# Layer of channel attention, latent attention and two LoRA-expert feed-forward passes

A Trainium2 kernel in raw Bass, and a series of changes to it. Each change is traced through the code, then its result is given.

The kernel keeps the token matrix `x` in SBUF and runs channel attention, a feed-forward pass, latent attention and a second feed-forward pass over it, with a layer norm (`ln`) before each. Every engine has its own instruction stream, and only explicit semaphores order the streams against each other. In `ffn`, the shapes give `NB` = 4 token blocks and `FT` = 4 hidden tiles: the tensor engine forms two experts' products in PSUM (`hidden`), the scalar engine writes a Relu to `r0`, and the vector engine combines it with `r1` into `r` (`mix_experts`). The tensor engine then accumulates `down` in bank `YB`, and `add_result` adds that bank to `x`. The semaphore `s_r` starts with a credit and rises by one per `mix_experts`; it both announces an `r` tile and releases the PSUM banks and `r0` slots.

## The inputs

The reference program's inputs, by name, type and shape:

~~~text
L0_attn_a_x: float32 [1, 2048, 128]
L0_attn_a_Wq: float32 [128, 128]
L0_attn_a_Wk: float32 [128, 128]
L0_attn_a_Wv: float32 [128, 128]
L0_attn_a_Wo: float32 [128, 128]
L0_attn_b_Wq: float32 [256, 128]
L0_attn_b_Wkv_down: float32 [64, 128]
L0_attn_b_Wk_up: float32 [256, 64]
L0_attn_b_Wv_up: float32 [256, 64]
L0_attn_b_Wo: float32 [128, 256]
L0_ffn_wi_w: float32 [512, 128]
L0_ffn_wo_w: float32 [128, 512]
L0_ffn_lora_As: float32 [8, 16, 128]
L0_ffn_lora_Bs: float32 [8, 512, 16]
L0_ffn_top_k_indices: int32 [2]
L0_ffn_top_k_values: float32 [2]
~~~

## The kernel

This version passes the check below.

~~~python
import numpy as np
import concourse.bass as bass
from concourse import mybir
from contextlib import ExitStack
def build(nc, x_in, a_wqT, a_wkT, a_wv, a_woT, b_wqT, b_wdT, b_wkT, b_wvT, b_woT,
          wiT, woT, lora_a, lora_bT, top_idx, top_val, row_expert, out):
    f32, f16, i32 = mybir.dt.float32, mybir.dt.float16, mybir.dt.int32
    ALU, ACT, AX = mybir.AluOpType, mybir.ActivationFunctionType, mybir.AxisListType.X
    ds = bass.ds
    P = 128
    N, D = x_in.shape
    TT = N // P
    BK = 512
    TB = BK // P
    NB = TT // TB
    EPS = 1e-5
    A_HEADS = 16
    AD = D // A_HEADS
    H, HD, LR = 8, 32, b_wdT.shape[1]
    HPG = 4
    HG = 2
    SCALE = float(HD) ** -0.5
    QC = 256
    NCH = N // QC
    QT = QC // P
    KB = N // P
    KP = KB // 2
    SK = 3 * HD
    STACK_DMAS = 16 * 4 * HPG, 16 * 6 * HPG
    MROW = 16 * 2
    SR = SK + 2
    U = 8
    KQ = KP // 2
    NM, NE = 4, 2
    F = wiT.shape[1]
    FT = F // P
    E2 = 2
    OF_FFN = 1, 3
    ER = lora_a.shape[0]
    ctx = ExitStack()
    with ctx:
        def sb(name, shape, dt=f32):
            return ctx.enter_context(nc.sbuf_tensor(name, shape, dt))
        def sem(name):
            return ctx.enter_context(nc.semaphore(name))
        x = sb("x", [P, TT, D])
        awq, awk, awv, awo = (sb(n, [P, D]) for n in ("awq", "awk", "awv", "awo"))
        bwq, bwd, bwk = sb("bwq", [P, H * HD]), sb("bwd", [P, LR]), sb("bwk", [LR, H * HD])
        bwv, bwo = sb("bwv", [LR, H * HD]), sb("bwo", [P, HG, D])
        wi, wo = sb("wi", [P, F]), sb("wo", [P, FT, D])
        la, lb = sb("la", [ER, D]), sb("lb", [ER, F])
        idx_i, rowx = sb("idx_i", [ER, E2], i32), sb("rowx", [ER, 1])
        tv = sb("tv", [P, E2])
        ident, zero16 = sb("ident", [P, P]), sb("zero16", [P, BK], f16)
        ones = sb("ones", [P, HD])
        idx_f, pick = sb("idx_f", [ER, E2]), sb("pick", [ER, E2])
        lbx = sb("lbx", [ER, E2, F])
        weff = sb("weff", [P, E2, F])
        wh, wl = sb("wh", [P, E2, F], f16), sb("wl", [P, E2, F], f16)
        stats, mean = sb("stats", [P, TT, 6]), sb("mean", [P, TT])
        std, rstd = sb("std", [P, TT]), sb("rstd", [P, TT])
        diff, shift = sb("diff", [P, TT]), sb("shift", [P, TT])
        wide = sb("wide", [P, 2, N])
        h = wide[:, 0, :].rearrange("p (t d) -> p t d", d=D)
        hT = wide[:, 1, :]
        hTh, hTl = (hT.bitcast(f16)[:, n * N:(n + 1) * N] for n in range(2))
        cmat, t1, zs = sb("cmat", [P, D]), sb("t1", [P, D]), sb("zs", [P, D])
        zmax, zsum, zrec = sb("zmax", [P, 1]), sb("zsum", [P, 1]), sb("zrec", [P, 1])
        ze, zn = sb("ze", [P, D]), sb("zn", [P, D])
        ntm, mix = sb("ntm", [P, D]), sb("mix", [P, D])
        work = sb("work", [P, (FT + 4) * BK])
        banks = work[:, :].rearrange("p (t n) -> p t n", n=BK)
        r, r0, r1 = banks[:, 0:FT, :], banks[:, FT:FT + 2, :], banks[:, FT + 2:FT + 4, :]
        latT = sb("latT", [LR, N])
        high, low = sb("high", [P, 2 * HG, N], f16), sb("low", [P, 2 * HG, N], f16)
        Qs, Ks = sb("Qs", [P, NCH, H, QC], f16), sb("Ks", [P, H, N], f16)
        V = sb("V", [P, KB, H * HD])
        vst = sb("vst", [P, HG, 2, P])
        prob = [half.rearrange("p (k h q) -> p k h q", k=2, q=QC)
                for half in (high[:, :, :].bitcast(f32).rearrange("p s n -> p (s n)"), work[:, :])]
        pair = low[:, :, :].bitcast(f32).rearrange("p s (h q) -> p (s h) q", q=QC).rearrange("p (k h) q -> p k h q", k=2)
        mpart, mcol = sb("mpart", [P, H, U]), sb("mcol", [P, H * QT])
        mh, ml = sb("mh", [H * QT, P], f16), sb("ml", [H * QT, P], f16)
        oraw, osum, orec = sb("oraw", [P, BK]), sb("osum", [P, BK]), sb("orec", [P, BK])
        lst = oraw[0:LR, 0:2 * P]
        oT = wide
        ps = ctx.enter_context(nc.psum_tensor("ps", [P, 8, BK], f32))
        MB0, EB0, OB, SB = 0, NM, NM + NE, NM + NE + 1
        VB = OB
        HB0, YB = 4, 0
        s_in = [sem(f"s_in{b}") for b in range(NB)]
        s_wa, s_wf, s_wb, s_out = (sem(n) for n in ("s_wa", "s_wf", "s_wb", "s_out"))
        s_gp, s_dv, s_shift = sem("s_gp"), sem("s_dv"), sem("s_shift")
        s_const, s_pick, s_weffp, s_weff = sem("s_const"), sem("s_pick"), sem("s_weffp"), sem("s_weff")
        s_st, s_ve = sem("s_st"), sem("s_ve")
        s_std, s_h, s_tr, s_hT = sem("s_std"), sem("s_h"), sem("s_tr"), sem("s_hT")
        s_hTh, s_wh, s_wsplit = sem("s_hTh"), sem("s_wh"), sem("s_wsplit")
        s_ap, s_az, s_am = sem("s_ap"), sem("s_az"), sem("s_am")
        s_ze, s_mask = sem("s_ze"), sem("s_mask")
        s_mixp, s_x1 = sem("s_mixp"), sem("s_x1")
        s_hid, s_r0, s_r1, s_r, s_dn, s_xf = (sem(n) for n in ("s_hid", "s_r0", "s_r1", "s_r", "s_dn", "s_xf"))
        s_lat, s_latc, s_qk, s_hi, s_lo, s_lst, s_vp, s_vc = (sem(n) for n in ("s_lat", "s_latc", "s_qk", "s_hi", "s_lo", "s_lst", "s_vp", "s_vc"))
        s_stack, s_lows, s_ones = [sem(f"s_stack{g}") for g in range(HG)], sem("s_lows"), sem("s_ones")
        s_sm, s_maxed, s_mcol, s_mT, s_mneg, s_mrow = (sem(n) for n in ("s_sm", "s_maxed", "s_mcol", "s_mT", "s_mneg", "s_mrow"))
        s_se, s_p, s_pv, s_vst = (sem(n) for n in ("s_se", "s_p", "s_pv", "s_vst"))
        s_pair = [sem(f"s_pair{g}") for g in range(HG)]
        s_quad, s_sum = [sem(f"s_quad{g}") for g in range(HG)], [sem(f"s_sum{g}") for g in range(HG)]
        s_oraw, s_osum, s_orec, s_oT = (sem(n) for n in ("s_oraw", "s_osum", "s_orec", "s_oT"))
        s_norm = sem("s_norm")
        s_wop, s_x3 = sem("s_wop"), sem("s_x3")
        block = ctx.enter_context(nc.Block())
        K_HIGH, K_LOW, Q_HIGH, Q_LOW = (0, 2), 1, (0, 1), 2
        def stack_of(n, row, hd):
            rows = slice(row * HD, (row + 1) * HD)
            return Qs[rows, :, hd, :] if n else Ks[rows, hd, :]
        def sum_of_pair(engine, q, odd, g):
            engine.wait_ge(s_p, q * 2 * U + (odd * U + NE + 4 * g + 4))
            hs = slice(g * HPG, (g + 1) * HPG)
            engine.tensor_tensor(pair[:, odd, hs, :], prob[odd][:, 0, hs, :], prob[odd][:, 1, hs, :],
                                 ALU.add).then_inc(s_pair[g], 1)
        def sum_of_four(engine, q, g):
            engine.wait_ge(s_pair[g], q * 2 + 4)
            hs = slice(g * HPG, (g + 1) * HPG)
            engine.tensor_tensor(pair[:, 1, hs, :], pair[:, 0, hs, :], pair[:, 1, hs, :], ALU.add).then_inc(s_quad[g], 1)
        nat = lambda t: t.rearrange("(t p) d -> p t d", p=P)
        @block.sync
        def _(sp):
            for b in range(NB):
                sp.dma_start(x[:, b * TB:(b + 1) * TB, :], nat(x_in)[:, b * TB:(b + 1) * TB, :]).then_inc(s_in[b], 16)
            for dst, src in ((awk, a_wkT), (awq, a_wqT), (awv, a_wv), (awo, a_woT)):
                sp.dma_start(dst[:, :], src).then_inc(s_wa, 16)
            for dst, src in ((bwq, b_wqT), (bwd, b_wdT), (bwk, b_wkT), (bwv, b_wvT)):
                sp.dma_start(dst[:, :], src).then_inc(s_wb, 16)
            sp.dma_start(bwo[:, :, :], b_woT.rearrange("(g p) d -> p g d", p=P)).then_inc(s_wb, 16)
            for g in range(HG):
                for n, (stack, rows) in enumerate(((Ks, K_HIGH), (Qs, Q_HIGH))):
                    slot = 2 * g + n
                    sp.wait_ge(s_hi, NB * (slot + 1))
                    for hh in range(HPG):
                        for row in rows:
                            dst = stack_of(n, row, HPG * g + hh)
                            src = high[hh * HD:(hh + 1) * HD, slot, :]
                            if n:
                                src = src.rearrange("r (c q) -> r c q", q=QC)
                            sp.dma_start(dst, src).then_inc(s_stack[g], 16)
            for n in range(2):
                slot = 2 + n
                sp.wait_ge(s_lo, NB * (slot + 1))
                for hh in range(HPG):
                    src = low[hh * HD:(hh + 1) * HD, slot, :]
                    if n:
                        src = src.rearrange("r (c q) -> r c q", q=QC)
                    sp.dma_start(stack_of(n, Q_LOW if n else K_LOW, HPG + hh), src).then_inc(s_stack[1], 16)
            def max_rows(chunk):
                sp.wait_ge(s_mneg, 2 * chunk + 2)
                for row, part in ((SK, mh), (SK + 1, ml)):
                    dst = Qs[row:row + 1, ds(chunk, 1), :, :].rearrange("o c h q -> o (c h q)")
                    sp.dma_start(dst, part[:, :]).then_inc(s_mrow, 16)
            max_rows(0)
            with sp.Fori(0, NCH - 1) as c:
                max_rows(c + 1)
            for b in range(NB):
                sp.wait_ge(s_xf, NB + b + 2)
                sp.dma_start(nat(out)[:, b * TB:(b + 1) * TB, :], x[:, b * TB:(b + 1) * TB, :]).then_inc(s_out, 16)
            sp.wait_ge(s_out, 16 * NB)
        @block.gpsimd
        def _(gp):
            gp.memset(ident[:, :], 0.0).then_inc(s_gp, 1)
            gp.wait_ge(s_gp, 1)
            gp.affine_select(out=ident[:, :], in_=ident[:, :], compare_op=ALU.not_equal, fill=1.0,
                             base=0, pattern=[[-1, P]], channel_multiplier=1).then_inc(s_const, 1)
            gp.memset(ones[:, :], 1.0).then_inc(s_const, 1)
            gp.memset(zero16[:, :], 0.0).then_inc(s_const, 1)
            gp.wait_ge(s_const, 3)
            gp.memset(Ks[SK:SR, :, :], 1.0).then_inc(s_ones, 1)
            gp.wait_ge(s_ones, 1)
            gp.wait_ge(s_az, 3)
            blocks = zs[:, :].rearrange("p (b j) -> p b j", j=AD)
            gp.affine_select(out=blocks, in_=blocks, compare_op=ALU.is_ge, fill=-1e30, base=0,
                             pattern=[[-AD, A_HEADS], [0, AD]], channel_multiplier=1).then_inc(s_gp, 1)
            gp.wait_ge(s_gp, 2)
            gp.affine_select(out=blocks, in_=blocks, compare_op=ALU.is_ge, fill=-1e30, base=AD - 1,
                             pattern=[[AD, A_HEADS], [0, AD]], channel_multiplier=-1).then_inc(s_mask, 1)
            gp.wait_ge(s_weff, E2)
            gp.tensor_copy(wh[:, :, :], weff[:, :, :]).then_inc(s_wh, 1)
            gp.wait_ge(s_wh, 1)
            gp.tensor_tensor(wl[:, :, :], weff[:, :, :], wh[:, :, :], ALU.subtract).then_inc(s_wsplit, 1)
            gp.wait_ge(s_lows, 2)
            gp.wait_ge(s_stack[1], STACK_DMAS[1])
            for g in range(HG):
                gp.sem_inc(s_pair[g], 2)
                gp.sem_inc(s_quad[g], 1)
            def of_both(q):
                gp.wait_ge(s_quad[0], q + 1)
                sum_of_pair(gp, q, 0, 0)
                gp.wait_ge(s_quad[1], q + 1)
                sum_of_pair(gp, q, 0, 1)
                gp.wait_ge(s_sum[0], q + 1)
                sum_of_pair(gp, q, 1, 0)
                gp.wait_ge(s_sum[1], q + 1)
                sum_of_pair(gp, q, 1, 1)
                sum_of_four(gp, q, 0)
            with gp.Fori(0, (NCH - 1) * KQ) as q:
                of_both(q)
            with gp.Fori((NCH - 1) * KQ, NCH * KQ) as q:
                gp.wait_ge(s_quad[0], q + 1)
                sum_of_pair(gp, q, 0, 0)
                gp.wait_ge(s_sum[0], q + 1)
                sum_of_pair(gp, q, 1, 0)
                sum_of_four(gp, q, 0)
        @block.scalar
        def _(act):
            for dst, src in ((la, lora_a), (lb, lora_bT), (wi, wiT)):
                act.dma_start(dst[:, :], src).then_inc(s_wf, 16)
            act.dma_start(wo[:, :, :], woT.rearrange("(t p) d -> p t d", p=P)).then_inc(s_wf, 16)
            act.dma_start(rowx[:, :], row_expert).then_inc(s_wf, 16)
            act.dma_start(idx_i[:, :], top_idx.partition_broadcast(ER)).then_inc(s_wf, 16)
            act.dma_start(tv[:, :], top_val.partition_broadcast(P)).then_inc(s_wf, 16)
            def ln(k):
                act.wait_ge(s_ve, k + 1)
                act.activation(std[:, :], std[:, :], ACT.Sqrt).then_inc(s_std, 1)
                act.wait_ge(s_shift, k + 1)
                for t in range(TT // 2, TT):
                    act.activation(h[:, t, :], x[:, t, :], ACT.Identity, bias=shift[:, t:t + 1],
                                   scale=rstd[:, t:t + 1]).then_inc(s_norm, 1)
                if k in OF_FFN:
                    for b in range(NB):
                        act.wait_ge(s_tr, NB * k + b + 1)
                        act.copy(hTh[:, b * BK:(b + 1) * BK], ps[:, b, :]).then_inc(s_hTh, 1)
                    return
                for b in range(NB // 2, NB):
                    act.wait_ge(s_tr, NB * k + b + 1)
                    act.wait_ge(s_hT, NB * k + b)
                    act.copy(hT[:, b * BK:(b + 1) * BK], ps[:, b, :]).then_inc(s_hT, 1)
            def ffn(k):
                with act.Fori(0, NB) as c:
                    for ft in range(FT):
                        act.wait_ge(s_hid, c * FT + (k * NB * FT + ft + 1))
                        act.wait_ge(s_r, c * FT + (k * NB * FT + ft + 1))
                        act.activation(r0[:, ft % 2, :], ps[:, HB0 + 2 * (ft % 2), :], ACT.Relu).then_inc(s_r0, 1)
            ln(0)
            act.wait_ge(s_am, 1)
            act.activation(ze[:, :], zs[:, :], ACT.Exp, bias=zmax[:, :], accum_out=zsum[:, :]).then_inc(s_ze, 1)
            ln(1)
            ffn(0)
            ln(2)
            for b in range(NB):
                act.wait_ge(s_lat, b + 1)
                act.copy(latT[:, b * BK:(b + 1) * BK], ps[0:LR, 4 + b, :]).then_inc(s_latc, 1)
            for n in range(2 * HG * NB):
                act.wait_ge(s_qk, n + 1)
                act.copy(high[:, n // NB, (n % NB) * BK:(n % NB + 1) * BK], ps[:, n % 4, :]).then_inc(s_hi, 1)
            with act.Fori(0, KP) as n:
                act.wait_ge(s_vp, n + 1)
                act.copy(lst, latT[:, ds(n * 2 * P, 2 * P)]).then_inc(s_lst, 1)
                act.wait_ge(s_vp, n + 2)
                act.copy(V[:, ds(n * 2, 2), :].rearrange("p a b -> p (a b)"), ps[:, VB, :]).then_inc(s_vc, 1)
            act.sem_inc(s_p, NE)
            act.preload_act_table(ACT.Exp)
            def exponentials(chunk, p, odd, between={}):
                n = chunk * KP + p
                for u in range(U):
                    g, k, hp = u // 4, (u // 2) % 2, u % 2
                    if u % 4 == 0:
                        act.wait_ge(s_pair[g], n + 1)
                    if u % 2 == 0:
                        act.wait_ge(s_pv, n * 4 + (2 * g + k + 1))
                    if u % 4 == 2:
                        act.wait_ge(s_pv, n * 4 + (2 * g + 6))
                        act.copy(vst[:, g, :, :], V[:, ds(p * 2, 2), g * P:(g + 1) * P]).then_inc(s_vst, 1)
                    act.wait_ge(s_se, n * U + (u + 1))
                    hs = slice(HPG * g + 2 * hp, HPG * g + 2 * hp + 2)
                    act.activation(prob[odd][:, k, hs, :].rearrange("p a b -> p (a b)"), ps[:, EB0 + u % NE, :],
                                   ACT.Exp, scale=SCALE).then_inc(s_p, 1)
                    if u in between:
                        between[u]()
            def take_values(chunk):
                act.wait_ge(s_pv, chunk * KP * 4 + (KP * 4 + 8))
                act.wait_ge(s_oT, chunk * HG + HG)
                act.copy(oraw[:, :], ps[:, OB, :]).then_inc(s_oraw, 1)
            def take_sums(chunk):
                for g in range(HG):
                    act.wait_ge(s_sum[g], chunk * KQ + (KQ + 1))
                act.wait_ge(s_orec, chunk * U + 1)
                act.copy(osum[:, :], ps[:, SB, :]).then_inc(s_osum, 1)
            def chunk_of(c):
                with act.Fori(0, KQ - 1) as i:
                    exponentials(c, i * 2 + 1, 1)
                    exponentials(c, i * 2 + 2, 0)
                exponentials(c, KP - 1, 1)
            exponentials(0, 0, 0)
            with act.Fori(0, NCH - 1) as c:
                chunk_of(c)
                exponentials(c + 1, 0, 0, {2: lambda: take_values(c), 7: lambda: take_sums(c)})
            chunk_of(NCH - 1)
            take_sums(NCH - 1)
            take_values(NCH - 1)
            ln(3)
            ffn(1)
        @block.vector
        def _(dve):
            chain = [0]
            def link(ins):
                chain[0] += 1
                ins.then_inc(s_dv, 1)
                dve.wait_ge(s_dv, chain[0])
            def statistics(b):
                for j in range(TB):
                    t = ds(b * TB + j, 1)
                    dve.bn_stats(stats[:, t, :], x[:, t, :]).then_inc(s_st, 1)
            def ln(k):
                dve.wait_ge(s_st, TT * (k + 1))
                even, odd = stats[:, :, 1], stats[:, :, 4]
                dve.tensor_tensor(mean[:, :], even, odd, ALU.add).then_inc(s_dv, 1)
                dve.tensor_tensor(std[:, :], stats[:, :, 2], stats[:, :, 5], ALU.add).then_inc(s_dv, 1)
                chain[0] += 2
                link(dve.tensor_tensor(diff[:, :], even, odd, ALU.subtract))
                dve.tensor_scalar(mean[:, :], mean[:, :], 0.5, None, ALU.mult).then_inc(s_dv, 1)
                chain[0] += 1
                link(dve.tensor_tensor(diff[:, :], diff[:, :], diff[:, :], ALU.mult))
                link(dve.scalar_tensor_tensor(std[:, :], diff[:, :], D / 4.0, std[:, :], ALU.mult, ALU.add))
                dve.tensor_scalar(std[:, :], std[:, :], 1.0 / D, EPS, ALU.mult, ALU.add).then_inc(s_ve, 1)
                dve.wait_ge(s_std, k + 1)
                link(dve.reciprocal(rstd[:, :], std[:, :]))
                dve.scalar_tensor_tensor(shift[:, :], mean[:, :], -1.0, rstd[:, :], ALU.mult, ALU.mult).then_inc(s_shift, 1)
                for t in range(TT // 2):
                    dve.tensor_scalar(h[:, t, :], x[:, t, :], mean[:, t:t + 1], rstd[:, t:t + 1],
                                      ALU.subtract, ALU.mult).then_inc(s_h, 1)
                if k in OF_FFN:
                    for b in range(NB):
                        dve.wait_ge(s_hTh, OF_FFN.index(k) * NB + b + 1)
                        cols = slice(b * BK, (b + 1) * BK)
                        dve.tensor_tensor(hTl[:, cols], ps[:, b, :], hTh[:, cols], ALU.subtract).then_inc(s_hT, 1)
                    return
                for b in range(NB // 2):
                    dve.wait_ge(s_tr, NB * k + b + 1)
                    dve.tensor_copy(hT[:, b * BK:(b + 1) * BK], ps[:, b, :]).then_inc(s_hT, 1)
            def ffn(k):
                def mix_experts(c, ft):
                    n = c * FT + (k * NB * FT + ft)
                    dve.wait_ge(s_hid, n + 1)
                    dve.tensor_scalar(r1[:, ft % 2, :], ps[:, HB0 + 2 * (ft % 2) + 1, :], 0.0, tv[:, 1:2],
                                      ALU.max, ALU.mult).then_inc(s_r1, 1)
                    dve.wait_ge(s_r1, n + 1)
                    dve.wait_ge(s_r0, n + 1)
                    dve.wait_ge(s_dn, n + 1)
                    dve.scalar_tensor_tensor(r[:, ft, :], r0[:, ft % 2, :], tv[:, 0:1], r1[:, ft % 2, :],
                                             ALU.mult, ALU.add).then_inc(s_r, 1)
                def add_result(c):
                    dve.wait_ge(s_dn, c * FT + (k * NB * FT + 2 * FT))
                    xs = x[:, ds(c * TB, TB), :].rearrange("p a b -> p (a b)")
                    dve.tensor_tensor(xs, ps[:, YB, :], xs, ALU.add).then_inc(s_xf, 1)
                    if k == 0:
                        dve.wait_ge(s_xf, c + 2)
                        statistics(c)
                mix_experts(0, 0)
                with dve.Fori(0, NB - 1) as c:
                    for ft in range(1, FT):
                        mix_experts(c, ft)
                    mix_experts(c + 1, 0)
                    add_result(c)
                for ft in range(1, FT):
                    mix_experts(NB - 1, ft)
                add_result(NB - 1)
            for b in range(NB):
                dve.wait_ge(s_in[b], 16)
                statistics(b)
            ln(0)
            dve.wait_ge(s_wf, 16 * 7)
            link(dve.tensor_copy(idx_f[:, :], idx_i[:, :]))
            link(dve.tensor_scalar(pick[:, :], idx_f[:, :], rowx[:, 0:1], None, ALU.is_equal))
            for e in range(E2):
                dve.tensor_scalar(lbx[:, e, :], lb[:, :], pick[:, e:e + 1], None, ALU.mult).then_inc(s_pick, 1)
            for n, dst in enumerate((cmat, t1)):
                dve.wait_ge(s_ap, n + 1)
                dve.tensor_copy(dst[:, :], ps[:, 4 + n, 0:D]).then_inc(s_az, 1)
            dve.wait_ge(s_ap, 3)
            dve.tensor_scalar(zs[:, :], ps[:, 4, 0:D], float(AD) ** -0.5, None, ALU.mult).then_inc(s_az, 1)
            for e in range(E2):
                dve.wait_ge(s_weffp, e + 1)
                dve.tensor_tensor(weff[:, e, :], ps[:, 6 + e, :], wi[:, :], ALU.add).then_inc(s_weff, 1)
            dve.wait_ge(s_mask, 1)
            link(dve.reduce_max(zrec[:, :], zs[:, :], axis=AX))
            dve.tensor_scalar(zmax[:, :], zrec[:, :], -1.0, None, ALU.mult).then_inc(s_am, 1)
            dve.wait_ge(s_ze, 1)
            dve.wait_ge(s_am, 1)
            link(dve.reciprocal(zrec[:, :], zsum[:, :]))
            dve.tensor_scalar(zn[:, :], ze[:, :], zrec[:, 0:1], None, ALU.mult).then_inc(s_az, 1)
            for n, (dst, bank) in enumerate(((ntm, 5), (mix, 4))):
                dve.wait_ge(s_ap, n + 4)
                dve.tensor_copy(dst[:, :], ps[:, bank, 0:D]).then_inc(s_az, 1)
            for b in range(NB):
                dve.wait_ge(s_mixp, b + 1)
                xs = x[:, b * TB:(b + 1) * TB, :].rearrange("p a b -> p (a b)")
                dve.tensor_tensor(xs, ps[:, b, :], xs, ALU.add).then_inc(s_x1, 1)
                dve.wait_ge(s_x1, b + 1)
                statistics(b)
            dve.sem_inc(s_r, 2)
            ln(1)
            ffn(0)
            ln(2)
            for n in range(2 * HG * NB):
                cols = slice((n % NB) * BK, (n % NB + 1) * BK)
                dve.wait_ge(s_hi, n + 1)
                dve.tensor_tensor(low[:, n // NB, cols], ps[:, n % 4, :], high[:, n // NB, cols],
                                  ALU.subtract).then_inc(s_lo, 1)
                if n % NB == NB - 1 and n < 2 * NB:
                    slot = n // NB
                    of_q = slot % 2
                    dve.wait_ge(s_lo, n + 1)
                    for hh in range(HPG):
                        dst = stack_of(of_q, Q_LOW if of_q else K_LOW, hh)
                        src = low[hh * HD:(hh + 1) * HD, slot, :]
                        if of_q:
                            src = src.rearrange("r (c q) -> r c q", q=QC)
                        last = dve.tensor_copy(dst, src)
                    last.then_inc(s_lows, 1)
            dve.sem_inc(s_maxed, NM)
            dve.sem_inc(s_oT, HG)
            dve.sem_inc(s_orec, 1)
            def maxima(chunk, hd, units=range(U)):
                for u in units:
                    dve.wait_ge(s_sm, chunk * H * U + (hd * U + (u + 1)))
                    dve.reduce_max(mpart[:, ds(hd, 1), u:u + 1], ps[:, MB0 + u % NM, :], axis=AX).then_inc(s_maxed, 1)
            def maxima_and_sum(chunk, hd, q):
                maxima(chunk, hd, range(0, 5))
                sum_of_four(dve, q, 1)
                maxima(chunk, hd, range(5, U))
            def columns(chunk):
                dve.wait_ge(s_maxed, chunk * H * U + (H * U + NM))
                dve.reduce_max(mcol[:, :], mpart[:, :, :].rearrange("p h (t j) -> p (h t) j", t=QT),
                               axis=AX).then_inc(s_mcol, 1)
                dve.wait_ge(s_mcol, chunk + 1)
            def split(chunk):
                dve.wait_ge(s_mT, chunk + 1)
                dve.wait_ge(s_mrow, chunk * MROW)
                mT = ps[0:H * QT, MB0 + 2 % NM, 0:P]
                dve.tensor_scalar(mh[:, :], mT, -1.0, None, ALU.mult).then_inc(s_mneg, 1)
                dve.wait_ge(s_mneg, chunk * 2 + 1)
                dve.scalar_tensor_tensor(ml[:, :], mT, -1.0, mh[:, :], ALU.mult, ALU.subtract).then_inc(s_mneg, 1)
            RP = BK // U
            def reciprocals(chunk, piece):
                dve.wait_ge(s_osum, chunk + 2)
                dve.wait_ge(s_oT, chunk * HG + HG)
                dve.reciprocal(orec[:, ds(piece * RP, RP)], osum[:, ds(piece * RP, RP)]).then_inc(s_orec, 1)
            def normalise(chunk):
                dve.wait_ge(s_oraw, chunk + 2)
                dve.wait_ge(s_orec, chunk * U + (U + 1))
                for g in range(HG):
                    dve.tensor_tensor(oT[:, g, ds(chunk * QC, QC)], oraw[:, g * QC:(g + 1) * QC],
                                      orec[:, g * QC:(g + 1) * QC], ALU.mult).then_inc(s_oT, 1)
            def with_maxima(c, of_last):
                with dve.Fori(0, KQ - 1) as i:
                    maxima(c + 1, i * 2 + 2)
                    if of_last:
                        reciprocals(c - 1, i * 2)
                    maxima_and_sum(c + 1, i * 2 + 3, c * KQ + i)
                    if of_last:
                        reciprocals(c - 1, i * 2 + 1)
                columns(c + 1)
                maxima(c + 2, 0, range(0, 2))
                split(c + 1)
                if of_last:
                    reciprocals(c - 1, U - 2)
                    reciprocals(c - 1, U - 1)
                maxima(c + 2, 0, range(2, U))
                if of_last:
                    normalise(c - 1)
                maxima_and_sum(c + 2, 1, c * KQ + (KQ - 1))
            with dve.Fori(0, H) as hd:
                maxima(0, hd)
            columns(0)
            maxima(1, 0, range(0, 2))
            split(0)
            maxima(1, 0, range(2, U))
            maxima(1, 1)
            with_maxima(0, False)
            with dve.Fori(1, NCH - 1) as c:
                with_maxima(c, True)
            with dve.Fori(0, KQ) as i:
                q = i + (NCH - 1) * KQ
                dve.wait_ge(s_quad[1], q + 1)
                sum_of_pair(dve, q, 0, 1)
                reciprocals(NCH - 2, i * 2)
                dve.wait_ge(s_sum[1], q + 1)
                sum_of_pair(dve, q, 1, 1)
                sum_of_four(dve, q, 1)
                reciprocals(NCH - 2, i * 2 + 1)
            normalise(NCH - 2)
            for piece in range(U):
                reciprocals(NCH - 1, piece)
            normalise(NCH - 1)
            for b in range(NB):
                dve.wait_ge(s_wop, b + 1)
                xs = x[:, b * TB:(b + 1) * TB, :].rearrange("p a b -> p (a b)")
                dve.tensor_tensor(xs, ps[:, b, :], xs, ALU.add).then_inc(s_x3, 1)
                dve.wait_ge(s_x3, b + 1)
                statistics(b)
            ln(3)
            ffn(1)
        @block.tensor
        def _(pe):
            mm = pe.matmul
            def transposed(k, then=None):
                for b in range(NB):
                    half = NB // 2
                    if b < half:
                        pe.wait_ge(s_h, TT // 2 * k + (b + 1) * TB)
                    else:
                        pe.wait_ge(s_norm, TT // 2 * k + (b - half + 1) * TB)
                    for t in range(TB):
                        last = pe.transpose(ps[:, b, t * P:(t + 1) * P], h[:, b * TB + t, :], ident[:, :])
                    last.then_inc(s_tr, 1)
                    if then:
                        then(b)
            def ffn(k):
                def hidden(c, ft):
                    pe.wait_ge(s_hT, c + (k * 2 * NB + NB + 1))
                    pe.wait_ge(s_r, c * FT + (k * NB * FT + ft + 1))
                    for e in range(E2):
                        for n, (w, h16) in enumerate(((wh, hTh), (wh, hTl), (wl, hTh))):
                            last = mm(ps[:, HB0 + 2 * (ft % 2) + e, :], w[:, e, ft * P:(ft + 1) * P],
                                      h16[:, ds(c * BK, BK)], start=(n == 0), stop=(n == 2))
                    last.then_inc(s_hid, 1)
                def down(c, ft):
                    pe.wait_ge(s_r, c * FT + (k * NB * FT + ft + 3))
                    if ft == 0:
                        pe.wait_ge(s_xf, c + (k * NB + 1))
                    for t in range(TB):
                        last = mm(ps[:, YB, t * P:(t + 1) * P], r[:, ft, t * P:(t + 1) * P], wo[:, ft, :],
                                  start=(ft == 0 and t == 0), stop=(ft == FT - 1), skip_group_check=True)
                    last.then_inc(s_dn, 1)
                def chunk(c, more):
                    for ft in range(1, FT):
                        hidden(c, ft)
                        down(c, ft - 1)
                    if more:
                        hidden(c + 1, 0)
                    down(c, FT - 1)
                hidden(0, 0)
                with pe.Fori(0, NB - 1) as c:
                    chunk(c, True)
                chunk(NB - 1, False)
            pe.wait_ge(s_const, 3)
            def lora(e):
                pe.wait_ge(s_pick, e + 1)
                mm(ps[:, 6 + e, :], la[:, :], lbx[:, e, :], start=True, stop=True).then_inc(s_weffp, 1)
            def gram(b):
                for t in range(b * TB, (b + 1) * TB):
                    last = mm(ps[:, 4, 0:D], h[:, t, :], h[:, t, :], start=(t == 0), stop=(t == TT - 1))
                if b == NB - 1:
                    last.then_inc(s_ap, 1)
            transposed(0, gram)
            pe.wait_ge(s_wa, 64)
            pe.wait_ge(s_az, 1)
            mm(ps[:, 5, 0:D], cmat[:, :], awk[:, :], start=True, stop=True).then_inc(s_ap, 1)
            lora(0)
            pe.wait_ge(s_az, 2)
            mm(ps[:, 4, 0:D], t1[:, :], awq[:, :], start=True, stop=True).then_inc(s_ap, 1)
            lora(1)
            pe.wait_ge(s_az, 4)
            mm(ps[:, 5, 0:D], zn[:, :], awv[:, :], start=True, stop=True).then_inc(s_ap, 1)
            pe.wait_ge(s_az, 5)
            mm(ps[:, 4, 0:D], ntm[:, :], awo[:, :], start=True, stop=True).then_inc(s_ap, 1)
            pe.wait_ge(s_az, 6)
            pe.wait_ge(s_hT, NB)
            for b in range(NB):
                for t in range(b * TB, (b + 1) * TB):
                    last = mm(ps[:, b, (t % TB) * P:(t % TB + 1) * P], hT[:, t * P:(t + 1) * P], mix[:, :],
                              start=True, stop=True)
                last.then_inc(s_mixp, 1)
            pe.wait_ge(s_x1, NB)
            pe.sem_inc(s_dn, FT)
            pe.wait_ge(s_wsplit, 1)
            pe.sem_inc(s_xf, 1)
            transposed(1)
            ffn(0)
            pe.wait_ge(s_xf, NB + 1)
            transposed(2)
            pe.wait_ge(s_hT, 3 * NB)
            pe.wait_ge(s_wb, 16 * 5)
            for b in range(NB):
                mm(ps[0:LR, 4 + b, :], bwd[:, :], hT[:, b * BK:(b + 1) * BK], start=True, stop=True).then_inc(s_lat, 1)
            pe.wait_ge(s_latc, NB)
            for n in range(2 * HG * NB):
                slot, b = n // NB, n % NB
                g, of_q = slot // 2, slot % 2
                w, rhs = (bwq, hT) if of_q else (bwk, latT)
                if n >= 4:
                    pe.wait_ge(s_lo, n - 3)
                mm(ps[:, n % 4, :], w[:, g * P:(g + 1) * P], rhs[:, b * BK:(b + 1) * BK],
                   start=True, stop=True).then_inc(s_qk, 1)
            pe.wait_ge(s_lo, 2 * HG * NB)
            pe.sem_inc(s_pv, 8)
            for g in range(HG):
                pe.sem_inc(s_sum[g], 1)
            pe.sem_inc(s_oraw, 1)
            pe.sem_inc(s_osum, 1)
            def score_max(chunk, hd, u):
                t, j = u // 4, u % 4
                pe.wait_ge(s_maxed, chunk * H * U + (hd * U + (u + 1)))
                at = chunk if isinstance(chunk, int) else chunk % NCH
                mm(ps[:, MB0 + u % NM, :], Qs[0:SK, ds(at, 1), ds(hd, 1), t * P:(t + 1) * P],
                   Ks[0:SK, ds(hd, 1), j * BK:(j + 1) * BK], start=True, stop=True).then_inc(s_sm, 1)
            def max_transpose(chunk):
                pe.wait_ge(s_mcol, chunk + 1)
                pe.wait_ge(s_maxed, chunk * H * U + (H * U + 3))
                pe.transpose(ps[0:H * QT, MB0 + 2 % NM, 0:P], mcol[:, :], ident[:, :]).then_inc(s_mT, 1)
            def score_exp(chunk, p, u):
                g, k, hp = u // 4, (u // 2) % 2, u % 2
                pe.wait_ge(s_p, (chunk * KP + p) * U + (u + 1))
                for a in range(2):
                    hd = HPG * g + 2 * hp + a
                    last = mm(ps[:, EB0 + u % NE, a * QC:(a + 1) * QC], Ks[0:SR, hd, ds(p * 2 * P + k * P, P)],
                              Qs[0:SR, ds(chunk, 1), hd, :], start=True, stop=True)
                last.then_inc(s_se, 1)
            def weigh(n, odd, g, k):
                if k == 0:
                    pe.wait_ge(s_vst, n * HG + (g + 1))
                pe.wait_ge(s_p, n * U + (NE + 4 * g + 2 * k + 2))
                for j in range(HPG):
                    last = mm(ps[j * HD:(j + 1) * HD, OB, g * QC:(g + 1) * QC], vst[:, g, k, j * HD:(j + 1) * HD],
                              prob[odd][:, k, HPG * g + j, :], start=False, stop=True, skip_group_check=True)
                last.then_inc(s_pv, 1)
            def total(q, g):
                pe.wait_ge(s_quad[g], q + 2)
                for j in range(HPG):
                    last = mm(ps[j * HD:(j + 1) * HD, SB, g * QC:(g + 1) * QC], ones[:, :],
                              pair[:, 1, HPG * g + j, :], start=False, stop=True, skip_group_check=True)
                last.then_inc(s_sum[g], 1)
            def clear(bank):
                mm(ps[:, bank, :], zero16[:, 0:P], zero16[:, :], start=True, stop=True)
            def first(chunk, head_of, rest):
                n, odd = chunk * KP, 0
                pe.wait_ge(s_mrow, chunk * MROW + MROW)
                for u in range(U):
                    score_max(*head_of, u)
                    score_exp(chunk, 0, u)
                    if rest and u == 1:
                        weigh(n - 1, 1 - odd, 1, 1)
                    if u == 4:
                        pe.wait_ge(s_oraw, chunk + 1)
                        clear(OB)
                    if u == 5:
                        weigh(n, 0, 0, 0)
                    if rest and u == 6:
                        total(chunk * KQ - 1, 0)
                if rest:
                    total(chunk * KQ - 1, 1)
                weigh(n, 0, 0, 1)
                weigh(n, 0, 1, 0)
            def first_four(chunk, heads=(None, None)):
                pair_of_blocks(chunk, 1, 1, heads[0])
                pe.wait_ge(s_osum, chunk + 1)
                clear(SB)
                pair_of_blocks(chunk, 2, 0, heads[1], q=chunk * KQ)
            ALL, WITH_TRANSPOSE = [[u] for u in range(U)], [[0], [1], [], [], [2], [3], [4, 5], [6, 7]]
            def pair_of_blocks(chunk, p, odd, head_of=None, transpose=False, q=None):
                n = chunk * KP + p
                for u in range(U):
                    if transpose and u == 2:
                        max_transpose(chunk + 1)
                    if transpose and u == 4:
                        pe.wait_ge(s_mneg, chunk * 2 + 4)
                    if head_of:
                        for v in (WITH_TRANSPOSE if transpose else ALL)[u]:
                            score_max(*head_of, v)
                    score_exp(chunk, p, u)
                    if u == 1:
                        weigh(n - 1, 1 - odd, 1, 1)
                    if u == 3:
                        weigh(n, odd, 0, 0)
                    if u == 5:
                        weigh(n, odd, 0, 1)
                    if u == 6 and q is not None:
                        total(q, 0)
                    if u == 7:
                        weigh(n, odd, 1, 0)
                    if u == 7 and q is not None:
                        total(q, 1)
            def values(n, k):
                if k == 0:
                    pe.wait_ge(s_lst, n + 1)
                    pe.wait_ge(s_vc, n + 1)
                last = mm(ps[:, VB, k * H * HD:(k + 1) * H * HD], lst[:, k * P:(k + 1) * P], bwv[:, :],
                          start=True, stop=True)
                if k:
                    last.then_inc(s_vp, 1)
            pe.sem_inc(s_vc, 1)
            pe.sem_inc(s_vp, 1)
            for g in range(HG):
                pe.wait_ge(s_stack[g], STACK_DMAS[g])
                pe.wait_ge(s_lows, 2)
                with pe.Fori(g * HPG, (g + 1) * HPG) as hd:
                    for u in range(U):
                        score_max(0, hd, u)
                        if u == 2 or u == 6:
                            values(hd, u // 4)
            pe.wait_ge(s_vc, KP + 1)
            for u in range(U):
                if u == 2:
                    max_transpose(0)
                    pe.wait_ge(s_mneg, 2)
                score_max(1, 0, u)
            first(0, (1, 1), False)
            with pe.Fori(0, NCH - 1) as c:
                first_four(c, ((c + 1, 2), (c + 1, 3)))
                with pe.Fori(1, KQ - 1) as i:
                    pair_of_blocks(c, i * 2 + 1, 1, (c + 1, i * 2 + 2))
                    pair_of_blocks(c, i * 2 + 2, 0, (c + 1, i * 2 + 3), q=c * KQ + i)
                pair_of_blocks(c, KP - 1, 1, (c + 2, 0), True)
                first(c + 1, (c + 2, 1), True)
            first_four(NCH - 1)
            with pe.Fori(1, KQ - 1) as i:
                pair_of_blocks(NCH - 1, i * 2 + 1, 1)
                pair_of_blocks(NCH - 1, i * 2 + 2, 0, q=i + (NCH - 1) * KQ)
            pair_of_blocks(NCH - 1, KP - 1, 1)
            weigh(NCH * KP - 1, 1, 1, 1)
            total(NCH * KQ - 1, 0)
            total(NCH * KQ - 1, 1)
            pe.wait_ge(s_maxed, (NCH * H + 2) * U + NM)
            for b in range(NB):
                pe.wait_ge(s_oT, HG * ((b + 1) * BK // QC + 1))
                for t in range(b * TB, (b + 1) * TB):
                    for g in range(HG):
                        last = mm(ps[:, b, (t % TB) * P:(t % TB + 1) * P], oT[:, g, t * P:(t + 1) * P], bwo[:, g, :],
                                  start=(g == 0), stop=(g == HG - 1))
                last.then_inc(s_wop, 1)
            transposed(3)
            ffn(1)
def kernel(**inputs):
    import concourse.bacc as bacc
    from concourse.bass_utils import run_bass_kernel_spmd
    a = {k: np.asarray(v) for k, v in inputs.items()}
    T = lambda v: np.ascontiguousarray(v.T)
    x = a["L0_attn_a_x"]
    experts, rank, d = a["L0_ffn_lora_As"].shape
    f = a["L0_ffn_lora_Bs"].shape[1]
    arrays = {
        "x_in": np.ascontiguousarray(x.reshape(-1, d)),
        "a_wqT": T(a["L0_attn_a_Wq"]), "a_wkT": T(a["L0_attn_a_Wk"]),
        "a_wv": np.ascontiguousarray(a["L0_attn_a_Wv"]), "a_woT": T(a["L0_attn_a_Wo"]),
        "b_wqT": T(a["L0_attn_b_Wq"]), "b_wdT": T(a["L0_attn_b_Wkv_down"]),
        "b_wkT": T(a["L0_attn_b_Wk_up"]), "b_wvT": T(a["L0_attn_b_Wv_up"]), "b_woT": T(a["L0_attn_b_Wo"]),
        "wiT": T(a["L0_ffn_wi_w"]), "woT": T(a["L0_ffn_wo_w"]),
        "lora_a": np.ascontiguousarray(a["L0_ffn_lora_As"].reshape(experts * rank, d)),
        "lora_bT": np.ascontiguousarray(a["L0_ffn_lora_Bs"].transpose(0, 2, 1).reshape(experts * rank, f)),
        "top_idx": np.ascontiguousarray(a["L0_ffn_top_k_indices"]),
        "top_val": np.ascontiguousarray(a["L0_ffn_top_k_values"]),
        "row_expert": np.repeat(np.arange(experts, dtype=np.float32), rank)[:, None],
    }
    nc = bacc.Bacc("TRN2", target_bir_lowering=False, num_devices=1)
    aps = [nc.dram_tensor(k, v.shape, mybir.dt.from_np(v.dtype), kind="ExternalInput").ap() for k, v in arrays.items()]
    out = nc.dram_tensor("out", arrays["x_in"].shape, mybir.dt.float32, kind="ExternalOutput").ap()
    build(nc, *aps, out)
    r = run_bass_kernel_spmd(nc, [arrays], core_ids=[0])
    return r.results[0]["out"].reshape(x.shape)
~~~

## The check

Each version is built for the chip and then run in the instruction-level simulator with its race detector on. The run must end, and the outputs must be finite and agree with the reference within bounds. A version can fail by a data race (a PSUM bank conflict among them), a semaphore race, a deadlock, NaN or inf, wrong values, a read of memory that it has not written, or a refusal by the build. The simulator fills memory that was never written with NaN and refuses most reads of bytes that still belong to an earlier tile.

## Change 1, to the kernel above

~~~diff
--- before.py
+++ after.py
@@ -304,8 +304,8 @@
                 chain[0] += 1
                 ins.then_inc(s_dv, 1)
                 dve.wait_ge(s_dv, chain[0])
-            def statistics(b):
-                for j in range(TB):
+            def statistics(b, tiles=range(TB)):
+                for j in tiles:
                     t = ds(b * TB + j, 1)
                     dve.bn_stats(stats[:, t, :], x[:, t, :]).then_inc(s_st, 1)
             def ln(k):
@@ -395,7 +395,7 @@
                 dve.tensor_tensor(xs, ps[:, b, :], xs, ALU.add).then_inc(s_x1, 1)
                 dve.wait_ge(s_x1, b + 1)
                 statistics(b)
-            dve.sem_inc(s_r, 2)
+            dve.sem_inc(s_r, 4)
             ln(1)
             ffn(0)
             ln(2)
@@ -523,7 +523,7 @@
                                       h16[:, ds(c * BK, BK)], start=(n == 0), stop=(n == 2))
                     last.then_inc(s_hid, 1)
                 def down(c, ft):
-                    pe.wait_ge(s_r, c * FT + (k * NB * FT + ft + 3))
+                    pe.wait_ge(s_r, c * FT + (k * NB * FT + ft + 5))
                     if ft == 0:
                         pe.wait_ge(s_xf, c + (k * NB + 1))
                     for t in range(TB):
~~~

This change gives `statistics` an optional tile range, raises the starting credit on `s_r` from 2 to 4, and raises the `s_r` threshold in `down` by 2. Two things are to be checked: whether `down` still starts only after its `r` tile is written, and whether `hidden` and the scalar `ffn` still reuse a `ps` bank or `r0` slot only after `mix_experts` has finished with it.

Write n for `c * FT + (k * NB * FT + ft)`. `mix_experts` n adds one to `s_r` when its write of `r[:, ft, :]` completes, so the count is then 4 + n + 1 = n + 5. `down` n waits for exactly n + 5, and the last one, n = 31, asks for 36 = 4 + 32. The call it waits for needs `hidden` n, which stands ahead of `down` n on the tensor queue. So `down` starts after its tile is written, and its wait can be met.

`hidden` n still waits for n + 1, which now proves only mix n - 4, while its banks were last used by n - 2. The tensor queue supplies the rest. It runs `down` n - 2 ahead of `hidden` n, and `down` n - 2 has waited for n + 3, which is mix n - 2. That call itself waited on `s_r0`, so the Relu read of the bank is over too.

The scalar engine writes `r0[:, ft % 2, :]` only when `s_hid` reaches n + 1, and `hidden` n raises it behind that same wait. Bank and slot are both free.

Verdict: it passes the check.

Result: the version passed the check.

## Change 2, on top of change 1

~~~diff
--- before.py
+++ after.py
@@ -87,7 +87,7 @@
         ps = ctx.enter_context(nc.psum_tensor("ps", [P, 8, BK], f32))
         MB0, EB0, OB, SB = 0, NM, NM + NE, NM + NE + 1
         VB = OB
-        HB0, YB = 4, 0
+        HB, YB = (6, 4, 2, 4), 0
         s_in = [sem(f"s_in{b}") for b in range(NB)]
         s_wa, s_wf, s_wb, s_out = (sem(n) for n in ("s_wa", "s_wf", "s_wb", "s_out"))
         s_gp, s_dv, s_shift = sem("s_gp"), sem("s_dv"), sem("s_shift")
@@ -236,8 +236,8 @@
                 with act.Fori(0, NB) as c:
                     for ft in range(FT):
                         act.wait_ge(s_hid, c * FT + (k * NB * FT + ft + 1))
-                        act.wait_ge(s_r, c * FT + (k * NB * FT + ft + 1))
-                        act.activation(r0[:, ft % 2, :], ps[:, HB0 + 2 * (ft % 2), :], ACT.Relu).then_inc(s_r0, 1)
+                        act.wait_ge(s_r, c * FT + (k * NB * FT + ft + 3))
+                        act.activation(r0[:, ft % 2, :], ps[:, HB[ft], :], ACT.Relu).then_inc(s_r0, 1)
             ln(0)
             act.wait_ge(s_am, 1)
             act.activation(ze[:, :], zs[:, :], ACT.Exp, bias=zmax[:, :], accum_out=zsum[:, :]).then_inc(s_ze, 1)
@@ -339,7 +339,7 @@
                 def mix_experts(c, ft):
                     n = c * FT + (k * NB * FT + ft)
                     dve.wait_ge(s_hid, n + 1)
-                    dve.tensor_scalar(r1[:, ft % 2, :], ps[:, HB0 + 2 * (ft % 2) + 1, :], 0.0, tv[:, 1:2],
+                    dve.tensor_scalar(r1[:, ft % 2, :], ps[:, HB[ft] + 1, :], 0.0, tv[:, 1:2],
                                       ALU.max, ALU.mult).then_inc(s_r1, 1)
                     dve.wait_ge(s_r1, n + 1)
                     dve.wait_ge(s_r0, n + 1)
@@ -516,10 +516,12 @@
             def ffn(k):
                 def hidden(c, ft):
                     pe.wait_ge(s_hT, c + (k * 2 * NB + NB + 1))
-                    pe.wait_ge(s_r, c * FT + (k * NB * FT + ft + 1))
+                    if ft == 2:
+                        pe.wait_ge(s_hT, (k * 2 + 2) * NB)
+                    pe.wait_ge(s_r, c * FT + (k * NB * FT + ft + (3 if ft % 2 else 1)))
                     for e in range(E2):
                         for n, (w, h16) in enumerate(((wh, hTh), (wh, hTl), (wl, hTh))):
-                            last = mm(ps[:, HB0 + 2 * (ft % 2) + e, :], w[:, e, ft * P:(ft + 1) * P],
+                            last = mm(ps[:, HB[ft] + e, :], w[:, e, ft * P:(ft + 1) * P],
                                       h16[:, ds(c * BK, BK)], start=(n == 0), stop=(n == 2))
                     last.then_inc(s_hid, 1)
                 def down(c, ft):
~~~

This change places the hidden products in banks given by `HB = (6, 4, 2, 4)` and adjusts the waits on `s_r` and `s_hT` to that layout. Two things are to be checked: whether each `s_r` wait in `hidden` covers the last `mix_experts` read of the bank it overwrites, and whether banks 2 and 3 are written only after their transposes have been copied to `hTh` and `hTl`.

Write n for `c * FT + (k * NB * FT + ft)`. With a credit of 4, `s_r` reaches n + 5 when mix n is done. Tiles 1 and 3 share banks 4 and 5, so their predecessor is n - 2, and odd `ft` waits for n + 3, which is mix n - 2. Tile 0 alone uses banks 6 and 7, and tile 2 alone uses 2 and 3; their predecessor is n - 4, and n + 1 is mix n - 4. Each mix waits on `s_r0`, so the Relu read is covered as well. The scalar wait of n + 3 frees the `r0` slot of n - 2; for n = 0 and 1 it asks for 3 and 4, which the credit holds.

`transposed` fills banks 0 to 3, and the subtraction into `hTl` follows the copy into `hTh` before adding to `s_hT`. The four `ln` calls bring that count to 4, 8, 12 and 16. At `ft == 2` the wait is `(k * 2 + 2) * NB`, 8 or 16, so all four banks are copied. Before banks 2 and 3 are transposed into again, `pe.wait_ge(s_xf, NB + 1)` stands behind every mix of the first pass.

Verdict: it passes the check.

Result: the version passed the check.

## Change 3, to the kernel above

~~~diff
--- before.py
+++ after.py
@@ -395,7 +395,7 @@
                 dve.tensor_tensor(xs, ps[:, b, :], xs, ALU.add).then_inc(s_x1, 1)
                 dve.wait_ge(s_x1, b + 1)
                 statistics(b)
-            dve.sem_inc(s_r, 2)
+            dve.sem_inc(s_r, 4)
             ln(1)
             ffn(0)
             ln(2)
~~~

This change raises the vector engine's starting credit on `s_r` from 2 to 4 and leaves every wait on `s_r` as it was. Two things are to be checked: whether the wait in `down` still implies that `mix_experts` has written the `r` tile it reads, and whether `hidden` and the scalar `ffn` still find their `ps` bank and `r0` slot released.

Write n for `c * FT + (k * NB * FT + ft)`. With the credit at 4, `s_r` reaches n + 5 when mix n is done, yet `down` n still waits for n + 3. `down(0, 0)` asks for 3, and `dve.sem_inc(s_r, 4)` runs before `ln(1)`, so the wait passes with no mix at all. Its `s_xf` wait of 1 is met by `pe.sem_inc(s_xf, 1)`.

In `ffn(0)` only `hidden(0, 0)` and `hidden(0, 1)` precede it on the tensor queue, and they ask for `s_hT` of 5 and `s_r` of 1 and 2. At that `s_hT` the vector queue still has three `hTl` subtractions ahead of `mix_experts(0, 0)`. The tile `r[:, 0, :]` lies in `work`, and no earlier instruction writes it. `down(0, 0)` reads it unwritten.

The release is broken too. `hidden(0, 2)` and the scalar engine's third Relu ask for 3, also met by credit, so bank 5 and `r0` slot 0 can be overwritten before mix 0 has read them. That comes later, because `hidden(0, 2)` is queued behind `down(0, 0)`.

Verdict: it reads memory that it has not written, or goes out of bounds.

Result: the version read memory that it had not written, or went out of bounds.

~~~text
RuntimeError: Attempt to read data for sbuf tensor work (id: 49) accessed memory that's uninitialized
~~~

## Change 4, on top of change 2

~~~diff
--- before.py
+++ after.py
@@ -350,18 +350,23 @@
                     dve.wait_ge(s_dn, c * FT + (k * NB * FT + 2 * FT))
                     xs = x[:, ds(c * TB, TB), :].rearrange("p a b -> p (a b)")
                     dve.tensor_tensor(xs, ps[:, YB, :], xs, ALU.add).then_inc(s_xf, 1)
-                    if k == 0:
-                        dve.wait_ge(s_xf, c + 2)
-                        statistics(c)
-                mix_experts(0, 0)
-                with dve.Fori(0, NB - 1) as c:
+                def tokens(c, first=False, last=False):
                     for ft in range(1, FT):
                         mix_experts(c, ft)
-                    mix_experts(c + 1, 0)
+                        if k == 0 and not first and ft < 3:
+                            dve.wait_ge(s_xf, c + 1)
+                            statistics(c - 1, range(2 * ft - 2, 2 * ft))
+                    if not last:
+                        mix_experts(c + 1, 0)
                     add_result(c)
-                for ft in range(1, FT):
-                    mix_experts(NB - 1, ft)
-                add_result(NB - 1)
+                mix_experts(0, 0)
+                tokens(0, first=True)
+                with dve.Fori(1, NB - 1) as c:
+                    tokens(c)
+                tokens(NB - 1, last=True)
+                if k == 0:
+                    dve.wait_ge(s_xf, NB + 1)
+                    statistics(NB - 1)
             for b in range(NB):
                 dve.wait_ge(s_in[b], 16)
                 statistics(b)
@@ -395,7 +400,7 @@
                 dve.tensor_tensor(xs, ps[:, b, :], xs, ALU.add).then_inc(s_x1, 1)
                 dve.wait_ge(s_x1, b + 1)
                 statistics(b)
-            dve.sem_inc(s_r, 4)
+            dve.sem_inc(s_r, 2)
             ln(1)
             ffn(0)
             ln(2)
~~~

This change moves the token statistics of the first `ffn` into the next block's `mix_experts` sequence through `tokens`, and sets the starting credit on `s_r` to 2. Two things are to be checked: whether each `statistics` call follows the `add_result` that completes its `x` tiles, and whether every `s_r` wait in `hidden`, `down` and the scalar `ffn` can be met by `mix_experts` calls that do not depend on it.

`add_result(c)` brings `s_xf` to c + 2, counting the tensor engine's credit of 1. Inside `tokens(c)` the wait is c + 1, which is `add_result(c - 1)`, issued earlier on the same vector queue. The final `statistics(NB - 1)` waits for 5, which is `add_result(3)`. The statistics follow their data.

The credit on `s_r` is now 2. For block 0, tile 0, the scalar `ffn` waits for `c * FT + (k * NB * FT + ft + 3)`, which is 3. The only source of a third count is `mix_experts(0, 0)`. That call finishes its `r1` product once `s_hid` is 1, and then stops at `dve.wait_ge(s_r0, n + 1)`, which asks for 1. Only the scalar engine's Relus add to `s_r0`, and the first of them is the one held back. The vector engine waits for the scalar engine, which waits for the vector engine, with `s_r` at 2 and `s_r0` at 0.

The tensor engine parks as well: `hidden(0, 1)` has odd `ft` and asks for 4. The `down` offset of 5 would also ask for mix n + 2, but every `down` is queued behind that `hidden`.

Verdict: it deadlocks.

Result: the version deadlocked.

~~~text
DeadlockException: Deadlock detected!
simulate(): machine quiescent with 6 timeline(s) still parked — deadlock:
  Core 0: DVE waits for ACT, ACT waits for DVE.
  The program has branches, so an instruction said to be still to come may never run.
  Core 0: DVE is stuck at I-1155 (EventSemaphore, just before kernel.py:347): s_r0 (Sem132) is 0 and must be >= 1. ACT I-307 (Activation, kernel.py:240) would add 1, but ACT is stuck at it; 7 more instructions would add to it.
  Core 0: ACT is stuck at I-307 (Activation, kernel.py:240): s_r (Sem134) is 2 and must be >= 3. DVE I-1156 (TensorScalarPtr, kernel.py:347) would add 1, but comes 1 instruction after I-1155, where DVE is stuck; 23 more instructions would add to it.
[cut]
~~~

## Change 5, to the kernel above

~~~diff
--- before.py
+++ after.py
@@ -523,7 +523,7 @@
                                       h16[:, ds(c * BK, BK)], start=(n == 0), stop=(n == 2))
                     last.then_inc(s_hid, 1)
                 def down(c, ft):
-                    pe.wait_ge(s_r, c * FT + (k * NB * FT + ft + 3))
+                    pe.wait_ge(s_r, c * FT + (k * NB * FT + ft + 5))
                     if ft == 0:
                         pe.wait_ge(s_xf, c + (k * NB + 1))
                     for t in range(TB):
~~~

This change raises the `s_r` threshold in `down` from an offset of 3 to 5 and leaves the starting credit on `s_r` at 2. Two things are to be checked: whether the `mix_experts` calls that `down` waits for need only `hidden` products issued earlier on the tensor engine, and whether the last `down` of each `ffn` waits for a count that `s_r` reaches.

Write n for `c * FT + (k * NB * FT + ft)`. With a credit of 2, `s_r` reaches n + 3 when mix n is done. `down` n now asks for n + 5, which is mix n + 2. In `ffn(0)` the tensor queue begins `hidden(0, 0)`, `hidden(0, 1)`, `down(0, 0)`, `hidden(0, 2)`.

The first two `hidden` ask for 1 and 2 and pass on the credit. They bring `s_hid` to 2, and mixes 0 and 1 complete, raising `s_r` to 4. `down(0, 0)` asks for 5, so it needs mix 2. That call starts with `dve.wait_ge(s_hid, n + 1)`, which is 3, and the third count comes from `hidden(0, 2)`, queued behind `down(0, 0)`. The tensor engine waits for the vector engine at 4 of 5, and the vector engine waits for the tensor engine at 2 of 3. Neither can move.

The end of each pass is short as well. `down` 15 asks for 20 while sixteen mixes bring `s_r` only to 18, and `down` 31 asks for 36 against 34. The circle at the first `down` closes before either is reached.

Verdict: it deadlocks.

Result: the version deadlocked.

~~~text
DeadlockException: Deadlock detected!
simulate(): machine quiescent with 6 timeline(s) still parked — deadlock:
  Core 0: DVE waits for PE, PE waits for DVE.
  The program has branches, so an instruction said to be still to come may never run.
  Core 0: DVE is stuck at I-1167 (TensorScalarPtr, kernel.py:342): s_hid (Sem131) is 2 and must be >= 3. PE I-2409 (Matmult, kernel.py:522) adds 1 on each pass of its loop, and PE is stuck in that loop at I-2414; 14 more instructions would add to it.
  Core 0: PE is stuck at I-2414 (RegisterAlu, just before kernel.py:530): s_r (Sem134) is 4 and must be >= 5. DVE I-1163 (TensorScalarPtr, kernel.py:347) adds 1 on each pass of its loop, and DVE is stuck in that loop at I-1167; 14 more instructions would add to it.
[cut]
~~~

## Change 6, on top of change 1

~~~diff
--- before.py
+++ after.py
@@ -395,7 +395,7 @@
                 dve.tensor_tensor(xs, ps[:, b, :], xs, ALU.add).then_inc(s_x1, 1)
                 dve.wait_ge(s_x1, b + 1)
                 statistics(b)
-            dve.sem_inc(s_r, 4)
+            dve.sem_inc(s_r, 2)
             ln(1)
             ffn(0)
             ln(2)
@@ -523,7 +523,7 @@
                                       h16[:, ds(c * BK, BK)], start=(n == 0), stop=(n == 2))
                     last.then_inc(s_hid, 1)
                 def down(c, ft):
-                    pe.wait_ge(s_r, c * FT + (k * NB * FT + ft + 5))
+                    pe.wait_ge(s_r, c * FT + (k * NB * FT + ft + 3))
                     if ft == 0:
                         pe.wait_ge(s_xf, c + (k * NB + 1))
                     for t in range(TB):
~~~

This change returns the starting credit on `s_r` to 2 and the `s_r` offset in `down` to 3, keeping the optional tile range of `statistics`. Two things are to be checked: whether credit and offset together make `down` wait for exactly the `mix_experts` write of its `r` tile, and whether the default range of `statistics` still covers all `TB` tiles at every call.

Write n for `c * FT + (k * NB * FT + ft)`. With a credit of 2, the count on `s_r` is 2 + n before mix n finishes and n + 3 after it. `down` n asks for n + 3, so it waits for the write of its own `r` tile and for no later one. That mix needs `hidden` n, which stands ahead of `down` n in the tensor queue. The last `down`, n = 31, asks for 34 = 2 + 32. `hidden` n and the Relu of n ask for n + 1, which is mix n - 2, the previous user of the same bank pair and the same `r0` slot under `ft % 2`.

`statistics(b, tiles=range(TB))` is called everywhere with `b` or `c` alone. The default is a `range` object, which starts afresh at each `for j in tiles`, so each call issues `TB` = 4 `bn_stats`. Four calls per stage give 16 increments of `s_st`: 16 after loading, 32 after the first residual, 48 after `ffn(0)`, 64 after the latent attention. `ln(k)` waits for `TT * (k + 1)`, the same four numbers.

Verdict: it passes the check.

Result: the version passed the check.
